# A change to a kernel

A Trainium2 kernel in raw Bass. Each change is traced through the code before it is run; then its result is given, and at the end why.

## The inputs

From the reference program:

~~~python
kernel_name = 'mk_cond_seq_d2_seqx_r8_9f6b7b'
~~~

The reference program's inputs, by name, type and shape:

~~~text
x: float32 [128, 32, 128]
cond_1024: float32 [128, 128]
L0_cond_Wqkv: float32 [128, 384]
L0_cond_bqkv: float32 [384]
L0_cond_Wproj: float32 [128, 128]
L0_cond_bproj: float32 [128]
L0_cond_W1: float32 [128, 512]
L0_cond_b1: float32 [512]
L0_cond_W2: float32 [512, 128]
L0_cond_b2: float32 [128]
L0_cond_Wt: float32 [128, 768]
L0_cond_bt: float32 [768]
L0_cond_g1: float32 [128]
L0_cond_be1: float32 [128]
L0_cond_g2: float32 [128]
L0_cond_be2: float32 [128]
L1_cond_norm1_w: float32 [128]
L1_cond_film1_w: float32 [128, 256]
L1_cond_film1_b: float32 [256]
L1_cond_q_w: float32 [128, 128]
L1_cond_q_b: float32 [128]
L1_cond_k_w: float32 [128, 128]
L1_cond_k_b: float32 [128]
L1_cond_v_w: float32 [128, 128]
L1_cond_v_b: float32 [128]
L1_cond_proj_w: float32 [128, 128]
L1_cond_proj_b: float32 [128]
L1_cond_norm2_w: float32 [128]
L1_cond_film2_w: float32 [128, 256]
L1_cond_film2_b: float32 [256]
L1_cond_mlp_w1: float32 [128, 512]
L1_cond_mlp_b1: float32 [512]
L1_cond_mlp_w2: float32 [512, 128]
L1_cond_mlp_b2: float32 [128]
~~~

## The kernel

This version passes the check below. Parts that the changes do not touch are left out, as marked.

~~~python
from contextlib import ExitStack
import concourse.bass as bass
from concourse import mybir
F32 = mybir.dt.float32
ALU = mybir.AluOpType
ACT = mybir.ActivationFunctionType
AX_X = mybir.AxisListType.X
P = 128
D = 128
NB = 128
L = 32
H, HD = 16, 8
FF = 512
NC = FF // P
TB = P // L
NT = NB * L // P
TG = 4
NG = NT // TG
GB = TG * TB
GN = TG * P
HQ = 4
VW = HD + 1
OW = H * VW
SCALE0 = HD ** -0.5
SCALE1 = D ** -0.5
OFF_BLOCK = -1.0e30
W_NAMES = [("Wt", 6 * D), ("film1", 2 * D), ("film2", 2 * D), ("Wproj", D), ("v1", D), ("proj1", D),
           ("Wqkv", 3 * D), ("W1_0", FF), ("W2_0", FF), ("q1", D), ("k1", D), ("W1_1", FF), ("W2_1", FF)]
W_AT, W_ALL = {}, 0
# ... lines 30 to 32 left out
C_NAMES = [("bt", 6), ("g1", 1), ("be1", 1), ("g2", 1), ("be2", 1), ("bq", 1), ("bk", 1), ("bv", 1), ("b1_0", NC),
           ("n1", 1), ("n2", 1), ("f1b", 2), ("f2b", 2), ("q1b", 1), ("k1b", 1), ("v1b", 1), ("b1_1", NC)]
C_AT, C_ALL = {}, 0
# ... lines 36 to 38 left out
R_NAMES = ["gate0", "gate1", "bproj0", "b2_0", "bproj1", "b2_1"]
def build(nc, x, cond, weights, columns, rows, out):
    with ExitStack() as ctx:
        def sb(name, shape):
            return ctx.enter_context(nc.sbuf_tensor(name, shape, F32))
        def sem(name):
            return ctx.enter_context(nc.semaphore(name))
        gates_d = nc.dram_tensor("gates_scratch", [NB, 2 * D], F32, kind="Internal").ap()
        values_d = nc.dram_tensor("values_scratch", [2, GN, OW], F32, kind="Internal").ap()
        X = sb("X", [P, NT, D])
        gate = sb("gate", [P, NT, 2 * D])
        W = sb("W", [P, W_ALL])
# ... lines 51 to 54 left out
        A, B = sb("A", [D, 4 * NB]), sb("B", [D, 4 * NB])
        t_mul, one_plus = sb("t_mul", [D, NB]), sb("one_plus", [D, 8])
        gate_b = sb("gate_b", [NB, 2 * D])
        vT, wvp, bcol = sb("vT", [D, D]), sb("wvp", [D, D]), sb("bcol", [D, 2, D])
        q_bias, k_bias, r_sums, r_mask = sb("q_bias", [D, 1]), sb("k_bias", [D, HQ]), sb("r_sums", [D, H]), sb("r_mask", [D, HQ])
        ident, mask, minus_half = (
            sb("ident", [P, P]), sb("mask", [P, P]), sb("minus_half", [P, TG]))
        kind = sb("kind", [P, 3, 4 * NG])
        stats, mv = sb("stats", [P, TG, 6]), sb("mv", [P, TG, 2])
        v_sb, mk, rstd, shift = (sb(n, [P, 2, TG]) for n in ("v_sb", "mk", "rstd", "shift"))
# ... lines 65 to 67 left out
        Qs = sb("Qs", [P, 2, GN])
        Vs = sb("Vs", [P, 2, TG * OW])
        Qx = sb("Qx", [P, 2, GB, HQ, L])
        Kx = sb("Kx", [P, 2, HQ, GN])
# ... lines 72 to 74 left out
        Ss, St = sb("Ss", [P, 2, GN]), sb("St", [P, 2, GN])
        PT = sb("PT", [P, TG, GN])
        rden, On, OTs = sb("rden", [P, 2, 2 * H]), sb("On", [P, 2, GN]), sb("OTs", [P, 2, GN])
        xg, yG, gb = sb("xg", [P, 2, GN]), sb("yG", [P, GN]), sb("gb", [P, GN])
        max1, nmax1 = sb("max1", [P, TG]), sb("nmax1", [P, 2, TG])
        den1, rden1 = sb("den1", [P, 2, TG]), sb("rden1", [P, TG])
        gT = Qx[:, :, :, :, :].rearrange("p v (n b) a t -> p v n (b a t)", n=NC)
        bank = [ctx.enter_context(nc.psum_tensor(f"bank{i}", [P, 512], F32)) for i in range(8)]
        hT_ps, y_ps = bank[0], bank[1]
# ... lines 84 to 92 left out
        stats_done, mv_done, v_ready, rstd_ready = sem("stats_done"), sem("mv_done"), sem("v_ready"), sem("rstd_ready")
        pool_chain, dve_chain = sem("pool_chain"), sem("dve_chain")
        xhat_ready, hT_ready, hA_ready, h_ready = (
            sem(n) for n in ("xhat_ready", "hT_ready", "hA_ready", "h_ready"))
        gb_ready, xg_ready, y_ready, y_used, x_updated = (
            sem(n) for n in ("gb_ready", "xg_ready", "y_ready", "y_used", "x_updated"))
# ... lines 99 to 105 left out
            sem(n) for n in ("s_ready", "smax_ready", "st_ready", "pt_ready", "pv_done"))
        s_used = [sem(f"s_used{i}") for i in range(2)]
        rden_ready, o_used, ot_ready, ot_moved = (sem(n) for n in ("rden_ready", "o_used", "ot_ready", "ot_moved"))
        qkv1_ready, qkv1_moved, s1_ready, s1_masked, max1_ready, sm1_ready, p1_ready, p1T_ready, p1T_moved, rden1_ready = (
            sem(n) for n in ("qkv1_ready", "qkv1_moved", "s1_ready", "s1_masked", "max1_ready", "sm1_ready", "p1_ready", "p1T_ready",
                             "p1T_moved", "rden1_ready"))
        u_ready, g_ready = sem("u_ready"), sem("g_ready")
        out_done = sem("out_done")
        def w(name, i=0, n=D):
            at = W_AT[name][0] + i * n
            return W[:, at:at + n]
        def c(name, i=0):
            at = C_AT[name][0] + i
            return col[:, at:at + 1]
        def r(name):
            return row[:, R_NAMES.index(name), :]
        def by_tile(ap):
            return ap.rearrange("p (t d) -> p t d", t=TG)
        def by_seq(ap):
            return ap.rearrange("p (b t) -> p b t", t=L)
        def wait(eng, s, n):
            if not isinstance(n, int) or n > 0:
                eng.wait_ge(s, n)
        def group_steps(eng, step, first=1, turns=3):
            for g in range(first):
                step(g, g % 2)
            with eng.Fori(0, turns) as i:
                step(i * 2 + first, first % 2)
                step(i * 2 + first + 1, (first + 1) % 2)
            for g in range(first + 2 * turns, NG):
                step(g, g % 2)
        def known(g, low, high):
            return not isinstance(g, int) or low <= g < high
        def x_group(gg):
            if isinstance(gg, int):
                g = gg % NG
                return slice(g * TG, (g + 1) * TG)
            return bass.ds(((gg) % NG) * TG, TG)
        def x_tile(gg, t):
            if isinstance(gg, int):
                return slice((gg % NG) * TG + t, (gg % NG) * TG + t + 1)
            return bass.ds((gg % NG) * TG + t, 1)
        def seqs(gg):
            if isinstance(gg, int):
                return slice(gg * GB, (gg + 1) * GB)
            return bass.ds(gg * GB, GB)
        def one(gg):
            return slice(gg, gg + 1) if isinstance(gg, int) else bass.ds(gg, 1)
        block = ctx.enter_context(nc.Block())
        @block.sync
        def _(sp):
# ... lines 157 to 207 left out
            for half in range(2):
                sp.wait_ge(x_updated, 4 * NG + 1 + half)
                tiles = slice(NT - TG + 2 * half, NT - TG + 2 * half + 2)
                sp.dma_start(ov[:, tiles, :], X[:, tiles, :]).then_inc(out_done, 16)
            sp.wait_ge(out_done, 16 * (NG + 1))
        @block.gpsimd
        def _(pool):
            pool.memset(ident[:, :], 0.0)
            pool.memset(minus_half[:, :], -0.5).then_inc(pool_chain, 1)
            pool.wait_ge(pool_chain, 1)
            pool.affine_select(out=ident[:, :], in_=ident[:, :], compare_op=ALU.not_equal, fill=1.0, base=0,
                               pattern=[[-1, P]], channel_multiplier=1).then_inc(consts_ready, 1)
            def power(gg, p):
                pool.wait_ge(v_ready, gg + 1)
                wait(pool, xhat_ready, gg - 1)
                pool.tensor_tensor(rstd[:, p, :], v_sb[:, p, :], minus_half[:, :], ALU.pow).then_inc(pool_chain, 1)
                pool.wait_ge(pool_chain, gg + 2)
                pool.tensor_tensor(shift[:, p, :], mk[:, p, :], rstd[:, p, :], ALU.mult).then_inc(rstd_ready, 1)
            def add_shift(gg, p, phase=0, g=-1):
                pool.wait_ge(hA_ready, gg + 1)
                if phase == 0:
                    wait(pool, qkv_ready, 3 * (g + 1))
                elif phase == 2:
                    pool.wait_ge(qkv1_ready, 3 * (g + 1))
                else:
                    pool.wait_ge(u_ready, NC * ((phase // 2) * NG + g + 1))
                pool.tensor_tensor(by_seq(h[:, p, :]), by_seq(hA[:, p, :]),
                                   B[:, seqs(gg)].unsqueeze(2).broadcast_to([P, GB, L]), ALU.add).then_inc(h_ready, 1)
# ... lines 236 to 241 left out
            def keep(phase, g, p):
                gg = phase * NG + g
                bias = r(["bproj0", "b2_0", "bproj1", "b2_1"][phase]).unsqueeze(1).broadcast_to([P, TG, D])
                wait(pool, x_updated, gg)
                if phase < 2:
                    wait(pool, xg_ready, gg)
                    pool.tensor_tensor(by_tile(gb[:, :]), gate[:, x_group(g), D * phase:D * (phase + 1)], bias,
                                       ALU.mult).then_inc(gb_ready, 1)
                    pool.wait_ge(gb_ready, gg + 1)
                    pool.tensor_tensor(by_tile(xg[:, p, :]), by_tile(gb[:, :]), X[:, x_group(g), :],
                                       ALU.add).then_inc(xg_ready, 1)
                else:
                    pool.tensor_tensor(by_tile(xg[:, p, :]), X[:, x_group(g), :], bias, ALU.add).then_inc(xg_ready, 1)
            def add_gated(phase, g, p):
                gg = phase * NG + g
                pool.wait_ge(y_used, gg + 2)
                at = x_group(g) if isinstance(g, int) else bass.ds((gg + NG) % NG * TG, TG)
                pool.tensor_tensor(X[:, at, :], by_tile(yG[:, :]), by_tile(xg[:, p, :]), ALU.add).then_inc(x_updated, 1)
# ... lines 260 to 270 left out
            def attention0(g, p):
# ... lines 272 to 283 left out
                if first:
# ... lines 285 to 288 left out
                    keep(0, g, p)
            def scale_rows(gg, p):
                pool.wait_ge(rstd_ready, gg + 1)
                if isinstance(gg, int) and gg == 2 * NG + 3:
                    pool.wait_ge(hT_ready, gg)
                else:
                    pool.wait_ge(hT_ready, gg - 1)
                at = x_group(gg % NG) if isinstance(gg, int) else bass.ds(gg % NG * TG, TG)
                pool.tensor_tensor(by_tile(xhat[:, p, :]), X[:, at, :],
                                   rstd[:, p, :].unsqueeze(2).broadcast_to([P, TG, D]), ALU.mult).then_inc(xhat_ready, 1)
            def attention1(g, p):
                power(2 * NG + g + 3, 1 - p)
                scale_rows(2 * NG + g + 3, 1 - p)
                if isinstance(g, int) and g == 0:
                    add_gated(1, 7, 1)
                keep(2, g, p)
                add_shift(2 * NG + g + 2, p, 2, g)
            def mlp(phase):
                def step(g, p):
                    gg = phase * NG + g
                    first = isinstance(g, int) and g == 0
                    if phase == 1 and first:
                        power(gg + 3, 1 - p)
                        pool.wait_ge(gates_in[2], 16 * TB)
                        keep(1, 0, 0)
                        add_gated(0, 7, 1)
                        add_shift(gg + 2, p, phase, g)
                        return
                    if phase == 1 or known(g, 0, 6):
                        add_shift(gg + 2, p, phase, g)
                    if phase == 1 or known(g, 0, 5):
                        power(gg + 3, 1 - p)
                    if phase == 1:
                        add_gated(1, g - 1, 1 - p)
                    keep(phase, g, p)
                return step
# ... lines 325 to 329 left out
        def _(dve):
            links = [0]
            def link(ins):
                links[0] += 1
                ins.then_inc(dve_pre, 1)
                dve.wait_ge(dve_pre, links[0])
# ... lines 336 to 338 left out
            dve.memset(kind[:, 1, 2 * NG:], 0.0)
            dve.memset(kind[:, 2, 0:2 * NG], 1e-5)
            dve.memset(kind[:, 2, 2 * NG:], 1e-6)
            dve.memset(Vs[:, :, :], 1.0)
            link(dve.memset(mask[:, :], OFF_BLOCK))
            for b in range(TB):
                last = dve.memset(mask[L * b:L * (b + 1), L * b:L * (b + 1)], 0.0)
            link(last)
            dve.wait_ge(consts_ready, 1)
            link(dve.tensor_reduce(r_sums[:, :], ident[:, :].rearrange("p (n d) -> p n d", d=HD), AX_X, ALU.add))
            link(dve.tensor_reduce(r_mask[:, :], r_sums[:, :].rearrange("p (a r) -> p r a", a=HQ), AX_X, ALU.add))
            def row_stats(gg, tiles=range(TG)):
                for t in tiles:
                    last = dve.bn_stats(stats[:, t, :], X[:, x_tile(gg, t), :])
                if tiles[-1] == TG - 1:
                    last.then_inc(stats_done, 1)
            def aggregate(gg, p, layer0=False):
                for t in range(TG):
                    last = dve.bn_aggr(mv[:, t, :], stats[:, t, :])
                last.then_inc(mv_done, 1)
                dve.wait_ge(mv_done, gg + 1)
                wait(dve, rstd_ready, gg - 1)
                if layer0:
                    dve.tensor_scalar(mk[:, p, :], mv[:, :, 0], -1.0, None, ALU.mult).then_inc(dve_chain, 1)
                    dve.tensor_scalar(v_sb[:, p, :], mv[:, :, 1], 1e-5, None, ALU.add).then_inc(v_ready, 1)
                    return
                dve.scalar_tensor_tensor(out=sqm[:, :], in0=mv[:, :, 0], scalar=kind[:, 0, one(gg)], in1=mv[:, :, 0],
                                         op0=ALU.mult, op1=ALU.mult).then_inc(dve_chain, 1)
                dve.tensor_scalar(mk[:, p, :], mv[:, :, 0], kind[:, 1, one(gg)], None, ALU.mult)
                dve.wait_ge(dve_chain, gg + 1)
                dve.scalar_tensor_tensor(out=v_sb[:, p, :], in0=sqm[:, :], scalar=kind[:, 2, one(gg)], in1=mv[:, :, 1],
                                         op0=ALU.add, op1=ALU.add).then_inc(v_ready, 1)
            def modulate(gg, p, stats_of=None):
                if stats_of is not None:
                    dve.wait_ge(stats_done, stats_of + 1)
                dve.wait_ge(hT_ready, gg + 1)
                wait(dve, h_ready, gg - 1)
                dve.tensor_tensor(by_seq(hA[:, p, :]), by_seq(hT_ps[:, :]),
                                  A[:, seqs(gg)].unsqueeze(2).broadcast_to([P, GB, L]), ALU.mult).then_inc(hA_ready, 1)
            def update(phase, g, p):
                gg = phase * NG + g
                if phase == 2:
                    dve.wait_ge(p1_ready, g + 1)
                    dve.reciprocal(rden1[:, :], den1[:, p, :]).then_inc(rden1_ready, 1)
                    dve.wait_ge(rden1_ready, g + 1)
                dve.wait_ge(y_ready, gg + 1)
                if phase < 2:
                    dve.wait_ge(x_updated, gg + 1)
                    dve.tensor_tensor(by_tile(yG[:, :]), by_tile(y_ps[:, :]), gate[:, x_group(g), D * phase:D * (phase + 1)],
                                      ALU.mult).then_inc(y_used, 1)
                elif phase == 2:
                    dve.wait_ge(xg_ready, gg + 1)
                    for t in range(TG):
                        last = dve.scalar_tensor_tensor(
                            out=X[:, x_tile(g, t), :], in0=y_ps[:, P * t:P * (t + 1)], scalar=rden1[:, t:t + 1],
                            in1=xg[:, p, P * t:P * (t + 1)], op0=ALU.mult, op1=ALU.add)
                    last.then_inc(x_updated, 1)
                else:
                    dve.wait_ge(xg_ready, gg + 1)
                    dve.tensor_tensor(X[:, x_group(g), :], by_tile(y_ps[:, :]), by_tile(xg[:, p, :]),
                                      ALU.add).then_inc(x_updated, 1)
            def row_max(g, t):
                if t % 2 == 0:
                    dve.wait_ge(s_ready, 4 * g + t + 1)
                    S = bank[4]
                else:
                    dve.wait_ge(s_copied, 2 * g + t // 2 + 1)
                    S = Sc
# ... lines 407 to 416 left out
            def o_bank(half):
                return bank[6 + half][:, 0:2 * OW].rearrange("p (n w) -> p n w", w=VW)
            def invert_sums(g, half):
                dve.wait_ge(pv_done, 4 * g + 2 * half + 2)
                dve.reciprocal(rden[:, half, :].unsqueeze(2), o_bank(half)[:, :, HD:VW]).then_inc(rden_ready, 1)
            def normalise(g, p, half):
                dve.wait_ge(rden_ready, 2 * g + half + 1)
                dve.tensor_tensor(On[:, p, 2 * P * half:2 * P * (half + 1)].rearrange("p (n d) -> p n d", d=HD),
                                  o_bank(half)[:, :, 0:HD], rden[:, half, :].unsqueeze(2).broadcast_to([P, 2 * H, HD]),
                                  ALU.mult).then_inc(o_used, 1)
            def softmax1(g, p, stats_of=None):
                dve.wait_ge(s1_ready, g + 1)
                dve.tensor_tensor(by_tile(Ss[:, p, :]), by_tile(bank[7][:, :]),
                                  mask[:, :].unsqueeze(1).broadcast_to([P, TG, P]), ALU.add).then_inc(s1_masked, 1)
                if stats_of is not None:
                    row_stats(stats_of, (0, 1))
                dve.wait_ge(s1_masked, g + 1)
                dve.tensor_reduce(max1[:, :], by_tile(Ss[:, p, :]), AX_X, ALU.max).then_inc(max1_ready, 1)
                if stats_of is not None:
                    row_stats(stats_of, (2, 3))
                    dve.wait_ge(stats_done, stats_of + 1)
                dve.wait_ge(max1_ready, g + 1)
                dve.tensor_scalar(nmax1[:, p, :], max1[:, :], -SCALE1, None, ALU.mult).then_inc(sm1_ready, 1)
            def first_stats(gg):
                dve.wait_ge(x_in[gg], 16)
                row_stats(gg)
                dve.wait_ge(stats_done, gg + 1)
                aggregate(gg, gg % 2, True)
            dve.wait_ge(condT_ready, 1)
# ... lines 446 to 507 left out
            def attention0(g, p):
# ... lines 509 to 529 left out
                if not first:
                    if p == 0:
                        dve.wait_ge(gates_in[1], 16 * TB)
                    update(0, g - 1, 1 - p)
                if known(g, 0, NG - 1):
                    turn(g + 1, 0)
                    row_max(g + 1, 1)
                if first:
                    dve.wait_ge(gates_in[0], 16 * TB)
            def mlp(phase):
                def step(g, p):
                    gg = phase * NG + g
                    if isinstance(g, int) and g == 0:
                        if phase == 1:
                            invert_sums(7, 1)
                            normalise(7, 1, 1)
                        else:
                            softmax1(7, 1)
                            update(2, 6, 0)
                    first = isinstance(g, int) and g == 0
                    if phase < 3 or known(g, 0, 5):
                        row_stats(gg + 3)
                    if first and phase == 1:
                        dve.wait_ge(stats_done, gg + 4)
                        aggregate(gg + 3, 1)
                        update(0, 7, 1)
                        dve.wait_ge(gates_in[2], 16 * TB)
                        modulate(gg + 2, p)
                    elif phase < 3 or known(g, 0, 5):
                        modulate(gg + 2, p, gg + 3)
                        aggregate(gg + 3, 1 - p)
                    elif g < 6:
                        modulate(gg + 2, p)
                    if first and phase == 3:
                        update(2, 7, 1)
                    elif not first:
                        update(phase, g - 1, 1 - p)
                return step
            def attention1(g, p):
                if known(g, 1, NG):
                    softmax1(g - 1, 1 - p, 2 * NG + g + 3)
                else:
                    row_stats(2 * NG + g + 3)
                    dve.wait_ge(stats_done, 2 * NG + g + 4)
                aggregate(2 * NG + g + 3, 1 - p)
                if isinstance(g, int) and g == 0:
                    update(1, 7, 1)
                if known(g, 2, NG):
                    update(2, g - 2, p)
                modulate(2 * NG + g + 2, p)
            group_steps(dve, attention0)
            group_steps(dve, mlp(1))
            group_steps(dve, attention1, first=2)
            group_steps(dve, mlp(3), turns=2)
            dve.wait_ge(xg_ready, 4 * NG)
            for half in range(2):
                dve.wait_ge(y_ready, 4 * NG + half)
                lo, hi = 2 * half, 2 * half + 2
                dve.tensor_tensor(X[:, NT - TG + lo:NT - TG + hi, :], by_tile(bank[6 + half][:, :])[:, lo:hi, :],
                                  by_tile(xg[:, 1, :])[:, lo:hi, :], ALU.add).then_inc(x_updated, 1)
        @block.scalar
        def _(act):
# ... lines 592 to 599 left out
            def apply(gg, p):
                act.wait_ge(rstd_ready, gg + 1)
                if isinstance(gg, int) and gg == 3 * NG + 3:
                    act.wait_ge(hT_ready, gg)
                else:
                    wait(act, hT_ready, gg - 1)
                for t in range(TG):
                    last = act.activation(xhat[:, p, P * t:P * (t + 1)], X[:, x_tile(gg, t), :], ACT.Identity,
                                          bias=shift[:, p, t:t + 1], scale=rstd[:, p, t:t + 1])
                last.then_inc(xhat_ready, 1)
# ... lines 610 to 635 left out
            def move_o(g, p):
                act.wait_ge(ot_ready, g + 1)
                act.activation(OTs[:, p, :], bank[1][:, :], ACT.Copy).then_inc(ot_moved, 1)
            def gelus(m, p, chunks=range(NC)):
                for n in chunks:
                    act.wait_ge(u_ready, NC * m + n + 1)
                    bias = c("b1_0" if m_layer[0] == 0 else "b1_1", n)
                    act.activation(gT[:, p, n, :], bank[2 + n][:, :], ACT.Gelu, bias=bias).then_inc(g_ready, 1)
# ... lines 644 to 687 left out
            def mlp(phase):
                def step(g, p):
                    m_layer[0] = phase // 2
                    m = (phase // 2) * NG + g
                    first = isinstance(g, int) and g == 0
                    if first and phase == 3:
                        exps1(7, 1)
                        move_p1(7, 1)
                    gelus(m, p, (0, 1))
                    if first and phase == 1:
                        move_o(7, 1)
                    gelus(m, p, (2, 3))
                    if first and phase == 1:
                        apply(NG + 2, 0)
                    if phase < 3 or not isinstance(g, int) or g < 5:
                        apply(phase * NG + g + 3, 1 - p)
                return step
            def exps1(g, p):
                act.wait_ge(sm1_ready, g + 1)
                act.wait_ge(x_updated, 2 * NG + g)
                for t in range(TG):
                    last = act.activation(St[:, p, P * t:P * (t + 1)], Ss[:, p, P * t:P * (t + 1)], ACT.Exp,
                                          scale=SCALE1, bias=nmax1[:, p, t:t + 1], accum_out=den1[:, p, t:t + 1])
                last.then_inc(p1_ready, 1)
            def move_p1(g, p):
                act.wait_ge(p1T_ready, g + 1)
                act.activation(PT[:, p, :], bank[6][:, :], ACT.Copy).then_inc(p1T_moved, 1)
            def move_qkv1(g, p, which):
                if which == 2 and known(g, 2, NG):
                    act.wait_ge(y_ready, 2 * NG + g - 1)
                act.wait_ge(qkv1_ready, 3 * g + which + 1)
                if which == 0:
                    act.activation(Qs[:, p, :], bank[2][:, :], ACT.Identity, bias=c("q1b")).then_inc(qkv1_moved, 1)
                elif which == 1:
                    act.activation(Kx[:, p, 0, :], bank[3][:, :], ACT.Identity, bias=c("k1b")).then_inc(qkv1_moved, 1)
                else:
                    act.activation(Vs[:, p, 0:GN], bank[4][:, :], ACT.Copy).then_inc(qkv1_moved, 1)
            def attention1(g, p):
                first = isinstance(g, int) and g == 0
                move_qkv1(g, p, 0)
                move_qkv1(g, p, 1)
                if not first:
                    exps1(g - 1, 1 - p)
                move_qkv1(g, p, 2)
                if not first:
                    move_p1(g - 1, 1 - p)
            group_steps(act, mlp(1))
            group_steps(act, attention1, first=2)
            group_steps(act, mlp(3), turns=2)
        @block.tensor
        def _(pe):
            pe.wait_ge(consts_ready, 1)
            pe.wait_ge(cond_in, 16)
            pe.transpose(bank[1][:, 0:NB], c_tok[:, :], ident[:, :]).then_inc(condT_ready, 1)
            def rows_T(gg, p):
                pe.wait_ge(xhat_ready, gg + 1)
                wait(pe, hA_ready, gg)
                for t in range(TG):
                    last = pe.transpose(hT_ps[:, P * t:P * (t + 1)], xhat[:, p, P * t:P * (t + 1)], ident[:, :])
                last.then_inc(hT_ready, 1)
# ... lines 748 to 761 left out
            def up(phase, g, p, chunks=range(NC)):
                m = (phase // 2) * NG + g
                pe.wait_ge(h_ready, phase * NG + g + 1)
                for n in chunks:
                    wait(pe, g_ready, NC * (m - 1) + n + 1)
                    last = pe.matmul(bank[2 + n][:, :], w(f"W1_{phase // 2}", n), h[:, p, :], start=True, stop=True)
                    last.then_inc(u_ready, 1)
# ... lines 769 to 876 left out
            def down(phase, g, p, y=(y_ps, y_ps)):
                gg, m = phase * NG + g, (phase // 2) * NG + g
                pe.wait_ge(g_ready, NC * (m + 1))
                if phase == 1:
                    pe.wait_ge(y_used, gg + 1)
                elif y[0] is y_ps:
                    pe.wait_ge(x_updated, gg + 1)
                for t in range(TG):
                    if y[0] is not y_ps and t == TG // 2:
                        last.then_inc(y_ready, 1)
                    for n in range(NC):
                        last = pe.matmul(y[t // 2][:, P * t:P * (t + 1)], gT[:, p, n, P * t:P * (t + 1)],
                                         w(f"W2_{phase // 2}", n), start=(n == 0), stop=(n == NC - 1))
                last.then_inc(y_ready, 1)
            def qkv1(g, p):
                pe.wait_ge(h_ready, 2 * NG + g + 1)
                wait(pe, qkv1_moved, 3 * g)
                pe.matmul(bank[2][:, :], w("q1"), h[:, p, :], start=True, stop=True).then_inc(qkv1_ready, 1)
                pe.matmul(bank[3][:, :], w("k1"), h[:, p, :], start=True, stop=True).then_inc(qkv1_ready, 1)
                for t in range(TG):
                    last = pe.matmul(bank[4][:, P * t:P * (t + 1)], h[:, p, P * t:P * (t + 1)], wvp[:, :],
                                     start=True, stop=True)
                last.then_inc(qkv1_ready, 1)
            def scores1(g, p):
                pe.wait_ge(qkv1_moved, 3 * g + 2)
                wait(pe, s1_masked, g)
                for t in range(TG):
                    at = slice(P * t, P * (t + 1))
                    last = pe.matmul(bank[7][:, at], Qs[:, p, at], Kx[:, p, 0, at], start=True, stop=True)
                last.then_inc(s1_ready, 1)
            def probs_T(g, p):
                pe.wait_ge(p1_ready, g + 1)
                for t in range(TG):
                    last = pe.transpose(bank[6][:, P * t:P * (t + 1)], St[:, p, P * t:P * (t + 1)], ident[:, :])
                last.then_inc(p1T_ready, 1)
            def values1(g, p):
                pe.wait_ge(p1T_moved, g + 1)
                pe.wait_ge(x_updated, 2 * NG + g + 1)
                for t in range(TG):
                    at = slice(P * t, P * (t + 1))
                    last = pe.matmul(y_ps[:, at], PT[:, p, at], Vs[:, p, at], start=True, stop=True)
                last.then_inc(y_ready, 1)
            def mlp(phase):
                def step(g, p):
                    gg = phase * NG + g
                    first = isinstance(g, int) and g == 0
                    if first and phase == 1:
                        output_T(7, 1)
                    elif first:
                        up(phase, g, p, (0, 1))
                        values1(6, 0)
                        up(phase, g, p, (2,))
                        probs_T(7, 1)
                        up(phase, g, p, (3,))
                    elif not (phase == 1 and isinstance(g, int) and g == 1):
                        up(phase, g, p)
                    if first and phase == 1:
                        up(1, 1, 1, (0, 1))
                        project0(7, 1)
                        up(1, 1, 1, (2, 3))
                    if phase < 3 or not isinstance(g, int) or g < 6:
                        rows_T(gg + 2, p)
                    if not first:
                        down(phase, g - 1, 1 - p)
                    elif phase == 3:
                        values1(7, 1)
                return step
            def attention1(g, p):
                first = isinstance(g, int) and g == 0
                if first:
                    pe.wait_ge(g_ready, NC * NG)
                qkv1(g, p)
                if known(g, 2, NG):
                    values1(g - 2, p)
                if first:
                    down(1, 7, 1)
                rows_T(2 * NG + g + 2, p)
                scores1(g, p)
                if known(g, 1, NG):
                    probs_T(g - 1, 1 - p)
            group_steps(pe, mlp(1), first=2)
            group_steps(pe, attention1, first=2)
            group_steps(pe, mlp(3), turns=2)
            down(3, 7, 1, (bank[6], bank[7]))
def kernel(x, cond_1024, L0_cond_Wqkv, L0_cond_bqkv, L0_cond_Wproj, L0_cond_bproj, L0_cond_W1, L0_cond_b1,
# ... lines 962 to 968 left out
    def by_a(m):
        return m.reshape(m.shape[:-1] + (HQ, HQ, HD)).swapaxes(-3, -2).reshape(m.shape)
    def chunks(m):
        return m.reshape(-1, P, m.shape[-1]).swapaxes(0, 1).reshape(P, -1)
# ... lines 973 to 993 left out
    aps = [nc.dram_tensor(n, a.shape, mybir.dt.from_np(a.dtype), kind="ExternalInput").ap() for n, a in arrays.items()]
    out = nc.dram_tensor("out", (NB * L, D), F32, kind="ExternalOutput").ap()
# ... lines 996 to 999 left out
~~~

## The check

Each version is built for the chip and then run in the instruction-level simulator with its race detector on. The run must end, and the outputs must be finite and agree with the reference within bounds. A version can fail by a data race, a semaphore race, a deadlock, NaN or inf, wrong values, a read of memory that it has not written, or a refusal by the build. The simulator fills memory that was never written with NaN and refuses most reads of bytes that still belong to an earlier tile.

## Change 1, to the kernel above

~~~diff
--- before.py
+++ after.py
@@ -23,7 +23,6 @@
 OW = H * VW
 SCALE0 = HD ** -0.5
 SCALE1 = D ** -0.5
-OFF_BLOCK = -1.0e30
 W_NAMES = [("Wt", 6 * D), ("film1", 2 * D), ("film2", 2 * D), ("Wproj", D), ("v1", D), ("proj1", D),
            ("Wqkv", 3 * D), ("W1_0", FF), ("W2_0", FF), ("q1", D), ("k1", D), ("W1_1", FF), ("W2_1", FF)]
 W_AT, W_ALL = {}, 0
@@ -57,8 +56,7 @@
         gate_b = sb("gate_b", [NB, 2 * D])
         vT, wvp, bcol = sb("vT", [D, D]), sb("wvp", [D, D]), sb("bcol", [D, 2, D])
         q_bias, k_bias, r_sums, r_mask = sb("q_bias", [D, 1]), sb("k_bias", [D, HQ]), sb("r_sums", [D, H]), sb("r_mask", [D, HQ])
-        ident, mask, minus_half = (
-            sb("ident", [P, P]), sb("mask", [P, P]), sb("minus_half", [P, TG]))
+        ident, minus_half = sb("ident", [P, P]), sb("minus_half", [P, TG])
         kind = sb("kind", [P, 3, 4 * NG])
         stats, mv = sb("stats", [P, TG, 6]), sb("mv", [P, TG, 2])
         v_sb, mk, rstd, shift = (sb(n, [P, 2, TG]) for n in ("v_sb", "mk", "rstd", "shift"))
@@ -76,8 +74,8 @@
         PT = sb("PT", [P, TG, GN])
         rden, On, OTs = sb("rden", [P, 2, 2 * H]), sb("On", [P, 2, GN]), sb("OTs", [P, 2, GN])
         xg, yG, gb = sb("xg", [P, 2, GN]), sb("yG", [P, GN]), sb("gb", [P, GN])
-        max1, nmax1 = sb("max1", [P, TG]), sb("nmax1", [P, 2, TG])
-        den1, rden1 = sb("den1", [P, 2, TG]), sb("rden1", [P, TG])
+        max1, den1, rden1 = sb("max1", [P, TG]), sb("den1", [P, TG]), sb("rden1", [P, TG])
+        ssq, squares = sb("ssq", [P, 2, TG]), sb("squares", [P, TG, D])
         gT = Qx[:, :, :, :, :].rearrange("p v (n b) a t -> p v n (b a t)", n=NC)
         bank = [ctx.enter_context(nc.psum_tensor(f"bank{i}", [P, 512], F32)) for i in range(8)]
         hT_ps, y_ps = bank[0], bank[1]
@@ -106,9 +104,9 @@
             sem(n) for n in ("s_ready", "smax_ready", "st_ready", "pt_ready", "pv_done"))
         s_used = [sem(f"s_used{i}") for i in range(2)]
         rden_ready, o_used, ot_ready, ot_moved = (sem(n) for n in ("rden_ready", "o_used", "ot_ready", "ot_moved"))
-        qkv1_ready, qkv1_moved, s1_ready, s1_masked, max1_ready, sm1_ready, p1_ready, p1T_ready, p1T_moved, rden1_ready = (
-            sem(n) for n in ("qkv1_ready", "qkv1_moved", "s1_ready", "s1_masked", "max1_ready", "sm1_ready", "p1_ready", "p1T_ready",
-                             "p1T_moved", "rden1_ready"))
+        qkv1_ready, qk1_moved, v1_moved, s1_ready, max1_ready, s1_used, p1_ready, den1_ready, rden1_ready, p1_scaled, pt1_ready, ssq_ready = (
+            sem(n) for n in ("qkv1_ready", "qk1_moved", "v1_moved", "s1_ready", "max1_ready", "s1_used", "p1_ready", "den1_ready",
+                             "rden1_ready", "p1_scaled", "pt1_ready", "ssq_ready"))
         u_ready, g_ready = sem("u_ready"), sem("g_ready")
         out_done = sem("out_done")
         def w(name, i=0, n=D):
@@ -123,6 +121,8 @@
             return ap.rearrange("p (t d) -> p t d", t=TG)
         def by_seq(ap):
             return ap.rearrange("p (b t) -> p b t", t=L)
+        def over_keys(ap):
+            return ap.unsqueeze(2).broadcast_to([P, TG, L])
         def wait(eng, s, n):
             if not isinstance(n, int) or n > 0:
                 eng.wait_ge(s, n)
@@ -217,11 +217,11 @@
             pool.wait_ge(pool_chain, 1)
             pool.affine_select(out=ident[:, :], in_=ident[:, :], compare_op=ALU.not_equal, fill=1.0, base=0,
                                pattern=[[-1, P]], channel_multiplier=1).then_inc(consts_ready, 1)
-            def power(gg, p):
+            def power(gg, p, skipped=0):
                 pool.wait_ge(v_ready, gg + 1)
                 wait(pool, xhat_ready, gg - 1)
                 pool.tensor_tensor(rstd[:, p, :], v_sb[:, p, :], minus_half[:, :], ALU.pow).then_inc(pool_chain, 1)
-                pool.wait_ge(pool_chain, gg + 2)
+                pool.wait_ge(pool_chain, gg + 2 - skipped)
                 pool.tensor_tensor(shift[:, p, :], mk[:, p, :], rstd[:, p, :], ALU.mult).then_inc(rstd_ready, 1)
             def add_shift(gg, p, phase=0, g=-1):
                 pool.wait_ge(hA_ready, gg + 1)
@@ -296,13 +296,17 @@
                 at = x_group(gg % NG) if isinstance(gg, int) else bass.ds(gg % NG * TG, TG)
                 pool.tensor_tensor(by_tile(xhat[:, p, :]), X[:, at, :],
                                    rstd[:, p, :].unsqueeze(2).broadcast_to([P, TG, D]), ALU.mult).then_inc(xhat_ready, 1)
+            def power1(gg, p):
+                pool.wait_ge(v_ready, gg + 1)
+                wait(pool, xhat_ready, gg - 1)
+                pool.tensor_tensor(rstd[:, p, :], v_sb[:, p, :], minus_half[:, :], ALU.pow).then_inc(rstd_ready, 1)
             def attention1(g, p):
-                power(2 * NG + g + 3, 1 - p)
-                scale_rows(2 * NG + g + 3, 1 - p)
                 if isinstance(g, int) and g == 0:
                     add_gated(1, 7, 1)
+                power1(2 * NG + g + 3, 1 - p)
+                scale_rows(2 * NG + g + 3, 1 - p)
+                add_shift(2 * NG + g + 2, p, 2, g)
                 keep(2, g, p)
-                add_shift(2 * NG + g + 2, p, 2, g)
             def mlp(phase):
                 def step(g, p):
                     gg = phase * NG + g
@@ -316,8 +320,10 @@
                         return
                     if phase == 1 or known(g, 0, 6):
                         add_shift(gg + 2, p, phase, g)
-                    if phase == 1 or known(g, 0, 5):
+                    if phase == 1:
                         power(gg + 3, 1 - p)
+                    elif known(g, 0, 5):
+                        power(gg + 3, 1 - p, NG)
                     if phase == 1:
                         add_gated(1, g - 1, 1 - p)
                     keep(phase, g, p)
@@ -339,11 +345,7 @@
             dve.memset(kind[:, 1, 2 * NG:], 0.0)
             dve.memset(kind[:, 2, 0:2 * NG], 1e-5)
             dve.memset(kind[:, 2, 2 * NG:], 1e-6)
-            dve.memset(Vs[:, :, :], 1.0)
-            link(dve.memset(mask[:, :], OFF_BLOCK))
-            for b in range(TB):
-                last = dve.memset(mask[L * b:L * (b + 1), L * b:L * (b + 1)], 0.0)
-            link(last)
+            link(dve.memset(Vs[:, :, :], 1.0))
             dve.wait_ge(consts_ready, 1)
             link(dve.tensor_reduce(r_sums[:, :], ident[:, :].rearrange("p (n d) -> p n d", d=HD), AX_X, ALU.add))
             link(dve.tensor_reduce(r_mask[:, :], r_sums[:, :].rearrange("p (a r) -> p r a", a=HQ), AX_X, ALU.add))
@@ -352,11 +354,11 @@
                     last = dve.bn_stats(stats[:, t, :], X[:, x_tile(gg, t), :])
                 if tiles[-1] == TG - 1:
                     last.then_inc(stats_done, 1)
-            def aggregate(gg, p, layer0=False):
+            def aggregate(gg, p, layer0=False, skipped=0):
                 for t in range(TG):
                     last = dve.bn_aggr(mv[:, t, :], stats[:, t, :])
                 last.then_inc(mv_done, 1)
-                dve.wait_ge(mv_done, gg + 1)
+                dve.wait_ge(mv_done, gg + 1 - skipped)
                 wait(dve, rstd_ready, gg - 1)
                 if layer0:
                     dve.tensor_scalar(mk[:, p, :], mv[:, :, 0], -1.0, None, ALU.mult).then_inc(dve_chain, 1)
@@ -365,7 +367,7 @@
                 dve.scalar_tensor_tensor(out=sqm[:, :], in0=mv[:, :, 0], scalar=kind[:, 0, one(gg)], in1=mv[:, :, 0],
                                          op0=ALU.mult, op1=ALU.mult).then_inc(dve_chain, 1)
                 dve.tensor_scalar(mk[:, p, :], mv[:, :, 0], kind[:, 1, one(gg)], None, ALU.mult)
-                dve.wait_ge(dve_chain, gg + 1)
+                dve.wait_ge(dve_chain, gg + 1 - skipped)
                 dve.scalar_tensor_tensor(out=v_sb[:, p, :], in0=sqm[:, :], scalar=kind[:, 2, one(gg)], in1=mv[:, :, 1],
                                          op0=ALU.add, op1=ALU.add).then_inc(v_ready, 1)
             def modulate(gg, p, stats_of=None):
@@ -377,22 +379,11 @@
                                   A[:, seqs(gg)].unsqueeze(2).broadcast_to([P, GB, L]), ALU.mult).then_inc(hA_ready, 1)
             def update(phase, g, p):
                 gg = phase * NG + g
-                if phase == 2:
-                    dve.wait_ge(p1_ready, g + 1)
-                    dve.reciprocal(rden1[:, :], den1[:, p, :]).then_inc(rden1_ready, 1)
-                    dve.wait_ge(rden1_ready, g + 1)
                 dve.wait_ge(y_ready, gg + 1)
                 if phase < 2:
                     dve.wait_ge(x_updated, gg + 1)
                     dve.tensor_tensor(by_tile(yG[:, :]), by_tile(y_ps[:, :]), gate[:, x_group(g), D * phase:D * (phase + 1)],
                                       ALU.mult).then_inc(y_used, 1)
-                elif phase == 2:
-                    dve.wait_ge(xg_ready, gg + 1)
-                    for t in range(TG):
-                        last = dve.scalar_tensor_tensor(
-                            out=X[:, x_tile(g, t), :], in0=y_ps[:, P * t:P * (t + 1)], scalar=rden1[:, t:t + 1],
-                            in1=xg[:, p, P * t:P * (t + 1)], op0=ALU.mult, op1=ALU.add)
-                    last.then_inc(x_updated, 1)
                 else:
                     dve.wait_ge(xg_ready, gg + 1)
                     dve.tensor_tensor(X[:, x_group(g), :], by_tile(y_ps[:, :]), by_tile(xg[:, p, :]),
@@ -424,19 +415,33 @@
                 dve.tensor_tensor(On[:, p, 2 * P * half:2 * P * (half + 1)].rearrange("p (n d) -> p n d", d=HD),
                                   o_bank(half)[:, :, 0:HD], rden[:, half, :].unsqueeze(2).broadcast_to([P, 2 * H, HD]),
                                   ALU.mult).then_inc(o_used, 1)
-            def softmax1(g, p, stats_of=None):
+            def softmax1(g, p):
                 dve.wait_ge(s1_ready, g + 1)
-                dve.tensor_tensor(by_tile(Ss[:, p, :]), by_tile(bank[7][:, :]),
-                                  mask[:, :].unsqueeze(1).broadcast_to([P, TG, P]), ALU.add).then_inc(s1_masked, 1)
-                if stats_of is not None:
-                    row_stats(stats_of, (0, 1))
-                dve.wait_ge(s1_masked, g + 1)
-                dve.tensor_reduce(max1[:, :], by_tile(Ss[:, p, :]), AX_X, ALU.max).then_inc(max1_ready, 1)
-                if stats_of is not None:
-                    row_stats(stats_of, (2, 3))
-                    dve.wait_ge(stats_done, stats_of + 1)
+                dve.tensor_reduce(max1[:, :], by_seq(bank[7][:, 0:P]), AX_X, ALU.max).then_inc(max1_ready, 1)
                 dve.wait_ge(max1_ready, g + 1)
-                dve.tensor_scalar(nmax1[:, p, :], max1[:, :], -SCALE1, None, ALU.mult).then_inc(sm1_ready, 1)
+                dve.tensor_tensor(by_seq(Ss[:, p, 0:P]), by_seq(bank[7][:, 0:P]), over_keys(max1[:, :]),
+                                  ALU.subtract).then_inc(s1_used, 1)
+            def normalise1(g, p):
+                dve.wait_ge(p1_ready, g + 1)
+                dve.tensor_reduce(den1[:, :], by_seq(St[:, p, 0:P]), AX_X, ALU.add).then_inc(den1_ready, 1)
+                dve.wait_ge(den1_ready, g + 1)
+                dve.reciprocal(rden1[:, :], den1[:, :]).then_inc(rden1_ready, 1)
+                dve.wait_ge(rden1_ready, g + 1)
+                dve.tensor_tensor(by_seq(St[:, p, P:2 * P]), by_seq(St[:, p, 0:P]), over_keys(rden1[:, :]),
+                                  ALU.mult).then_inc(p1_scaled, 1)
+                dve.wait_ge(p1_scaled, g + 1)
+                if known(g, 2, NG):
+                    dve.wait_ge(y_ready, 2 * NG + g - 1)
+                dve.transpose(PT[:, p, 0:P], St[:, p, P:2 * P]).then_inc(pt1_ready, 1)
+            def move_v1(g, p):
+                dve.wait_ge(qkv1_ready, 3 * g + 3)
+                if known(g, 2, NG):
+                    dve.wait_ge(y_ready, 2 * NG + g - 1)
+                dve.tensor_copy(Vs[:, p, 0:GN], bank[4][:, :]).then_inc(v1_moved, 1)
+            def mean_square(gg, p):
+                dve.wait_ge(ssq_ready, gg - 2 * NG - 2)
+                wait(dve, rstd_ready, gg - 1)
+                dve.tensor_scalar(v_sb[:, p, :], ssq[:, p, :], 1.0 / D, 1e-6, ALU.mult, ALU.add).then_inc(v_ready, 1)
             def first_stats(gg):
                 dve.wait_ge(x_in[gg], 16)
                 row_stats(gg)
@@ -539,12 +544,14 @@
             def mlp(phase):
                 def step(g, p):
                     gg = phase * NG + g
+                    skipped = 0 if phase == 1 else NG
                     if isinstance(g, int) and g == 0:
                         if phase == 1:
                             invert_sums(7, 1)
                             normalise(7, 1, 1)
                         else:
                             softmax1(7, 1)
+                            normalise1(7, 1)
                             update(2, 6, 0)
                     first = isinstance(g, int) and g == 0
                     if phase < 3 or known(g, 0, 5):
@@ -556,8 +563,8 @@
                         dve.wait_ge(gates_in[2], 16 * TB)
                         modulate(gg + 2, p)
                     elif phase < 3 or known(g, 0, 5):
-                        modulate(gg + 2, p, gg + 3)
-                        aggregate(gg + 3, 1 - p)
+                        modulate(gg + 2, p, gg + 3 - skipped)
+                        aggregate(gg + 3, 1 - p, False, skipped)
                     elif g < 6:
                         modulate(gg + 2, p)
                     if first and phase == 3:
@@ -566,17 +573,19 @@
                         update(phase, g - 1, 1 - p)
                 return step
             def attention1(g, p):
-                if known(g, 1, NG):
-                    softmax1(g - 1, 1 - p, 2 * NG + g + 3)
-                else:
-                    row_stats(2 * NG + g + 3)
-                    dve.wait_ge(stats_done, 2 * NG + g + 4)
-                aggregate(2 * NG + g + 3, 1 - p)
-                if isinstance(g, int) and g == 0:
+                first = isinstance(g, int) and g == 0
+                if not first:
+                    softmax1(g - 1, 1 - p)
+                    normalise1(g - 1, 1 - p)
+                move_v1(g, p)
+                if first:
+                    mean_square(2 * NG + g + 3, 1 - p)
                     update(1, 7, 1)
+                modulate(2 * NG + g + 2, p)
+                if not first:
+                    mean_square(2 * NG + g + 3, 1 - p)
                 if known(g, 2, NG):
                     update(2, g - 2, p)
-                modulate(2 * NG + g + 2, p)
             group_steps(dve, attention0)
             group_steps(dve, mlp(1))
             group_steps(dve, attention1, first=2)
@@ -692,7 +701,6 @@
                     first = isinstance(g, int) and g == 0
                     if first and phase == 3:
                         exps1(7, 1)
-                        move_p1(7, 1)
                     gelus(m, p, (0, 1))
                     if first and phase == 1:
                         move_o(7, 1)
@@ -703,34 +711,32 @@
                         apply(phase * NG + g + 3, 1 - p)
                 return step
             def exps1(g, p):
-                act.wait_ge(sm1_ready, g + 1)
-                act.wait_ge(x_updated, 2 * NG + g)
-                for t in range(TG):
-                    last = act.activation(St[:, p, P * t:P * (t + 1)], Ss[:, p, P * t:P * (t + 1)], ACT.Exp,
-                                          scale=SCALE1, bias=nmax1[:, p, t:t + 1], accum_out=den1[:, p, t:t + 1])
-                last.then_inc(p1_ready, 1)
-            def move_p1(g, p):
-                act.wait_ge(p1T_ready, g + 1)
-                act.activation(PT[:, p, :], bank[6][:, :], ACT.Copy).then_inc(p1T_moved, 1)
-            def move_qkv1(g, p, which):
-                if which == 2 and known(g, 2, NG):
-                    act.wait_ge(y_ready, 2 * NG + g - 1)
+                act.wait_ge(s1_used, g + 1)
+                if known(g, 2, NG):
+                    act.wait_ge(pt1_ready, g - 1)
+                act.activation(St[:, p, 0:P], Ss[:, p, 0:P], ACT.Exp, scale=SCALE1).then_inc(p1_ready, 1)
+            def sum_squares(gg, p, tiles):
+                if tiles[0] == 0:
+                    act.wait_ge(x_updated, gg - NG + 2)
+                    act.wait_ge(v_ready, gg - 1)
+                for t in tiles:
+                    last = act.activation(squares[:, t, :], X[:, x_tile(gg, t), :], ACT.Square, accum_out=ssq[:, p, t:t + 1])
+                if tiles[-1] == TG - 1:
+                    last.then_inc(ssq_ready, 1)
+            def move_qk1(g, p, which):
                 act.wait_ge(qkv1_ready, 3 * g + which + 1)
                 if which == 0:
-                    act.activation(Qs[:, p, :], bank[2][:, :], ACT.Identity, bias=c("q1b")).then_inc(qkv1_moved, 1)
-                elif which == 1:
-                    act.activation(Kx[:, p, 0, :], bank[3][:, :], ACT.Identity, bias=c("k1b")).then_inc(qkv1_moved, 1)
+                    act.activation(Qs[:, p, :], bank[2][:, :], ACT.Identity, bias=c("q1b")).then_inc(qk1_moved, 1)
                 else:
-                    act.activation(Vs[:, p, 0:GN], bank[4][:, :], ACT.Copy).then_inc(qkv1_moved, 1)
+                    act.activation(Kx[:, p, 0, :], bank[3][:, :], ACT.Identity, bias=c("k1b")).then_inc(qk1_moved, 1)
             def attention1(g, p):
                 first = isinstance(g, int) and g == 0
-                move_qkv1(g, p, 0)
-                move_qkv1(g, p, 1)
                 if not first:
                     exps1(g - 1, 1 - p)
-                move_qkv1(g, p, 2)
-                if not first:
-                    move_p1(g - 1, 1 - p)
+                sum_squares(2 * NG + g + 3, 1 - p, (0, 1))
+                move_qk1(g, p, 0)
+                move_qk1(g, p, 1)
+                sum_squares(2 * NG + g + 3, 1 - p, (2, 3))
             group_steps(act, mlp(1))
             group_steps(act, attention1, first=2)
             group_steps(act, mlp(3), turns=2)
@@ -890,31 +896,32 @@
                 last.then_inc(y_ready, 1)
             def qkv1(g, p):
                 pe.wait_ge(h_ready, 2 * NG + g + 1)
-                wait(pe, qkv1_moved, 3 * g)
+                wait(pe, qk1_moved, 2 * g)
                 pe.matmul(bank[2][:, :], w("q1"), h[:, p, :], start=True, stop=True).then_inc(qkv1_ready, 1)
                 pe.matmul(bank[3][:, :], w("k1"), h[:, p, :], start=True, stop=True).then_inc(qkv1_ready, 1)
+                wait(pe, v1_moved, g)
                 for t in range(TG):
                     last = pe.matmul(bank[4][:, P * t:P * (t + 1)], h[:, p, P * t:P * (t + 1)], wvp[:, :],
                                      start=True, stop=True)
                 last.then_inc(qkv1_ready, 1)
             def scores1(g, p):
-                pe.wait_ge(qkv1_moved, 3 * g + 2)
-                wait(pe, s1_masked, g)
+                pe.wait_ge(qk1_moved, 2 * g + 2)
+                wait(pe, s1_used, g)
                 for t in range(TG):
-                    at = slice(P * t, P * (t + 1))
-                    last = pe.matmul(bank[7][:, at], Qs[:, p, at], Kx[:, p, 0, at], start=True, stop=True)
+                    for b in range(TB):
+                        at = slice(P * t + L * b, P * t + L * (b + 1))
+                        last = pe.matmul(bank[7][L * b:L * (b + 1), L * t:L * (t + 1)], Qs[:, p, at], Kx[:, p, 0, at],
+                                         start=True, stop=True)
                 last.then_inc(s1_ready, 1)
-            def probs_T(g, p):
-                pe.wait_ge(p1_ready, g + 1)
-                for t in range(TG):
-                    last = pe.transpose(bank[6][:, P * t:P * (t + 1)], St[:, p, P * t:P * (t + 1)], ident[:, :])
-                last.then_inc(p1T_ready, 1)
             def values1(g, p):
-                pe.wait_ge(p1T_moved, g + 1)
+                pe.wait_ge(pt1_ready, g + 1)
+                pe.wait_ge(v1_moved, g + 1)
                 pe.wait_ge(x_updated, 2 * NG + g + 1)
                 for t in range(TG):
-                    at = slice(P * t, P * (t + 1))
-                    last = pe.matmul(y_ps[:, at], PT[:, p, at], Vs[:, p, at], start=True, stop=True)
+                    for b in range(TB):
+                        rows_of = slice(L * b, L * (b + 1))
+                        last = pe.matmul(y_ps[rows_of, P * t:P * (t + 1)], PT[rows_of, p, L * t:L * (t + 1)],
+                                         Vs[rows_of, p, P * t:P * (t + 1)], start=True, stop=True)
                 last.then_inc(y_ready, 1)
             def mlp(phase):
                 def step(g, p):
@@ -925,9 +932,7 @@
                     elif first:
                         up(phase, g, p, (0, 1))
                         values1(6, 0)
-                        up(phase, g, p, (2,))
-                        probs_T(7, 1)
-                        up(phase, g, p, (3,))
+                        up(phase, g, p, (2, 3))
                     elif not (phase == 1 and isinstance(g, int) and g == 1):
                         up(phase, g, p)
                     if first and phase == 1:
@@ -946,14 +951,12 @@
                 if first:
                     pe.wait_ge(g_ready, NC * NG)
                 qkv1(g, p)
-                if known(g, 2, NG):
-                    values1(g - 2, p)
                 if first:
                     down(1, 7, 1)
                 rows_T(2 * NG + g + 2, p)
+                if known(g, 2, NG):
+                    values1(g - 2, p)
                 scores1(g, p)
-                if known(g, 1, NG):
-                    probs_T(g - 1, 1 - p)
             group_steps(pe, mlp(1), first=2)
             group_steps(pe, attention1, first=2)
             group_steps(pe, mlp(3), turns=2)
~~~

### Trace

1. The hunks in order.
 - `OFF_BLOCK` and `mask` go.
 - `nmax1` goes, `den1` loses its second slot, and `ssq` [P,2,4] and `squares` [P,4,128] arrive.
 - The layer 1 semaphores are renamed: `qk1_moved`, `v1_moved`, `s1_used`, `den1_ready`, `p1_scaled`, `pt1_ready`, `ssq_ready`.
 - `over_keys` is added.
 - `power` takes `skipped`; `power1` is added; Pool's `attention1` is reordered.
 - The DVE preamble drops the mask links; `aggregate` takes `skipped`.
 - `update(2)` uses the plain add. `softmax1` works on bank 7 columns 0:128. `normalise1`, `move_v1` and `mean_square` are new.
 - ACT loses `move_p1` and gains `sum_squares`; `move_qk1` covers banks 2 and 3.
 - PE: `qkv1` waits `v1_moved`, `scores1` and `values1` run in 32-blocks, `probs_T` (bank 6) goes, `values1` moves after `rows_T`.

2. Space and names. `squares` adds 2048 bytes per partition and `mask` returns 512, a small growth. attention0, row_max, turn, exps and other parts are left out, so whether an unseen line uses a removed name or a literal `dve_pre` count cannot be checked; no printed line does.

3. Skipped counters. `stats_done`, `mv_done` and `dve_chain` get one increment per gg from 0 to 18, which is 19; attention1 (gg 19 to 26) adds none. At phase 3, g=0, gg+3=27: `mv_done` waits for 27+1-8=20, the 20th. `modulate(gg + 2, p, gg + 3 - skipped)` waits `stats_done` 20, the same. `pool_chain` is 1+19 before it, and `power(27)` waits 27+2-8=21. At gg=31 the three DVE waits are 24 and Pool's is 25. All agree. `v_ready` and `rstd_ready` still count every gg, through `mean_square` and `power1`.

4. `x_updated` offset. `update(0,0)` waits `x_updated` 1 before anything printed adds to it, and the output waits 4*NG+1 for index 31's first half, so the count after index k is k+2. `sum_squares` at gg=19 waits 13, index 11, group 3 in phase 1: right. At gg=24 it waits 18, index 16, group 0 after phase 2; `update(2,0)` runs at DVE step 2 and the wait at ACT step 5. At gg=26 it waits index 18, DVE step 4.

5. Is `ssq` reused safely? `act.wait_ge(v_ready, gg - 1)` means index gg-2 has been consumed. `mean_square(19)` waits `ssq_ready` 1, and `rstd_ready` 18 frees `v_sb[p]`.

6. `squares` has one slot, written every step by ACT. Is step g's write ordered after step g-1's? ACT at step g first runs `exps1(g-1)`, which waits `s1_used` g. DVE gives that in `softmax1(g-1)` at its step g, after its step g-1 passed `mean_square`, which waited for step g-1's `ssq_ready`. So all four earlier writes have finished.

7. Scores layout. `bank[7][L*b:L*(b+1), L*t:L*(t+1)]` gets Q[128,32]ᵀK[128,32]: partition 32b+i is query i of sequence b, columns 32t are its keys in tile t. All 16 blocks cover the 128x128 area. Each is one `start=True, stop=True` matmul, so clearing bits for its quadrant loses no sum. `by_seq` gives [P,4,32], and max1 [P,4] matches `over_keys`. No off-block score exists, so no mask is needed. The subtract has one PSUM and one SBUF input, both from partition 0.

8. Transpose. `dve.transpose(PT[:, p, 0:P], St[:, p, P:2 * P])` covers 128x128. The Trainium skill's VectorE page states that this gives independently transposed 32x32 blocks, not one full transpose. That is what is wanted: PT[32b+key, 32t+query]. `values1` then has lhsT [32 keys, 32 queries] and rhs Vs[32 keys, 128], giving [32 queries, 128] at `y_ps[rows_of, ...]`. Division by the sum occurred in `normalise1`, so the plain add in `update(2)` is right.

9. Are the tile positions legal? Inputs and output start at 0, 32, 64 or 96. The Trainium skill's TensorE page allows these for rows and columns. The tiles are (32b,32b): row tiles differ, but so do output quadrants. The PSUM page reports measured collisions between row tiles in one bank × quadrant; it also quotes a broader vendor warning naming the bank. Two blocks in one quadrant share b, hence one row tile. The measured condition is not met; the broader warning leaves a residual risk.

10. `St`, `Ss`, `PT` reuse. `exps1(g)` waits `pt1_ready` g-1, so `normalise1(g-2)` is over. `softmax1(g)` overwrites Ss[p] after DVE waited `p1_ready` g-1. `normalise1(g)` waits `y_ready` 2NG+g-1, which is `values1(g-2)`, freeing PT[p]. In the loop g-1 begins at 1, where the waits are 0 and 16, both already met. Each DVE read-after-write has its wait: `max1_ready`, `den1_ready`, `rden1_ready`, `p1_scaled`.

11. `Qs` and `Kx`: `move_qk1(g)` follows `exps1(g-1)`, whose `s1_used` g implies `scores1(g-1)` ended, so slot p from g-2 is free. `Vs`: `move_v1(g)` waits `values1(g-2)` and `values1(g)` waits `v1_moved` g+1.

12. Bank 4 at the change to phase 3: `up(3,0,(2,3))` writes it, and its g_ready wait covers only layer 0. Could DVE still be in `move_v1(7)`? Before it PE runs `values1(6,0)`, waiting `x_updated` 23, index 21, `update(2,5)`. DVE issues that in step 7 after `move_v1(7)`, and VectorE is strict FIFO. Ordered. Banks 2 and 3 are covered by `scores1(7)` waiting `qk1_moved` 16.

13. Deadlock, step 0. PE: qkv1(0), down(1,7), rows_T(18), scores1(0). DVE: move_v1(0) on `qkv1_ready` 3, mean_square(19) on ACT's squares, update(1,7) on `y_ready` 16, modulate(18). Pool: add_gated(1,7), power1(19), scale_rows(19) on `hT_ready` 19, add_shift(18), keep. ACT needs `v_ready` 18 (phase 1) and `qkv1_ready`. Every wait points backward.

14. Step 2. PE qkv1(2) needs h 19 (add_shift(18), Pool step 0), then rows_T(20) needs xhat 21 (Pool step 1), then values1(0) needs `pt1_ready` 1 (DVE step 1) and `x_updated` 17 (index 15). DVE: softmax1(1), normalise1(1) on ACT's exps1(1), move_v1(2) on `y_ready` 17, modulate(20), mean_square(21), update(2,0) with keep(2,0). No cycle. A middle step g has the same shape, values1(g-2) needing update(2,g-3) from DVE step g-1.

15. Tail. DVE phase 3 first: softmax1(7), normalise1(7) on `y_ready` 22 (values1(5), PE step 7) and ACT's exps1(7), update(2,6) on values1(6). PE: values1(6) needs `pt1_ready` 7 from DVE step 7; values1(7) needs `x_updated` 24, index 22, then update(2,7). Closes. `down(3,7)` into banks 6 and 7 comes after values1(7), which had `pt1_ready` 8, hence after softmax1(7)'s reads.

16. Pool reorder: `add_shift` still waits `qkv1_ready` 3(g+1) for h[p]; `keep(2,g)` waits index 2NG+g-2 for xg[p]. `power1` omits shift, and `scale_rows` reads only rstd. `ssq`/D + 1e-6 is mean square plus epsilon; `kind[:, 1, 2 * NG:]` of 0.0 shows that layer 1 subtracts no mean.

17. Weighing. No fault is found in counts, layout or waits. The riskiest new access is the single-slot `squares` with bank 4's change of reader; `ssq_ready` before `s1_used`, and `values1(6)`'s `x_updated` wait, close them. What remains is the row-tiled matmuls sharing bank 1, and unseen lines. The forecast is that this version passes.

Verdict before the run: it passes the check (chance of passing: 80 in 100).

### Result

The version failed with a data race.

~~~text
RaceCondition: Single-core race (core 0)
READ(xg) without proper synchronization with prior op WRITE(xg) which is Pool instruction #131, but this READ is only synchronized with Pool instructions through #130.
Prior Instruction I-585 :  PL TensorTensor wait:S[gb_ready]>=16 out=[dt.float32@xg_set+512:[[1024, 128], [1, 512]]] in=[dt.float32@gb_set:[[512, 128], [1, 512]], dt.float32@X_set+3584:[[4096, 128], [1, 512]]] op=AluOpType.add  update:S[xg_ready]++1
Current Instruction I-587 :  PL TensorTensor wait:S[y_used]>=17 out=[dt.float32@X_set+3584:[[4096, 128], [1, 512]]] in=[dt.float32@yG_set:[[512, 128], [1, 512]], dt.float32@xg_set+512:[[1024, 128], [1, 512]]] op=AluOpType.add  update:S[x_updated]++1
~~~

## Why change 1 failed

Another version passed the same check. Against the failing version:

~~~diff
--- before.py
+++ after.py
@@ -302,6 +302,7 @@
                 pool.tensor_tensor(rstd[:, p, :], v_sb[:, p, :], minus_half[:, :], ALU.pow).then_inc(rstd_ready, 1)
             def attention1(g, p):
                 if isinstance(g, int) and g == 0:
+                    pool.wait_ge(xg_ready, 2 * NG)
                     add_gated(1, 7, 1)
                 power1(2 * NG + g + 3, 1 - p)
                 scale_rows(2 * NG + g + 3, 1 - p)
@@ -913,10 +914,11 @@
                         last = pe.matmul(bank[7][L * b:L * (b + 1), L * t:L * (t + 1)], Qs[:, p, at], Kx[:, p, 0, at],
                                          start=True, stop=True)
                 last.then_inc(s1_ready, 1)
-            def values1(g, p):
+            def wait_values1(g):
                 pe.wait_ge(pt1_ready, g + 1)
                 pe.wait_ge(v1_moved, g + 1)
                 pe.wait_ge(x_updated, 2 * NG + g + 1)
+            def values1(p):
                 for t in range(TG):
                     for b in range(TB):
                         rows_of = slice(L * b, L * (b + 1))
@@ -931,7 +933,8 @@
                         output_T(7, 1)
                     elif first:
                         up(phase, g, p, (0, 1))
-                        values1(6, 0)
+                        wait_values1(6)
+                        values1(0)
                         up(phase, g, p, (2, 3))
                     elif not (phase == 1 and isinstance(g, int) and g == 1):
                         up(phase, g, p)
@@ -944,7 +947,8 @@
                     if not first:
                         down(phase, g - 1, 1 - p)
                     elif phase == 3:
-                        values1(7, 1)
+                        wait_values1(7)
+                        values1(1)
                 return step
             def attention1(g, p):
                 first = isinstance(g, int) and g == 0
@@ -955,8 +959,10 @@
                     down(1, 7, 1)
                 rows_T(2 * NG + g + 2, p)
                 if known(g, 2, NG):
-                    values1(g - 2, p)
+                    wait_values1(g - 2)
                 scores1(g, p)
+                if known(g, 2, NG):
+                    values1(p)
             group_steps(pe, mlp(1), first=2)
             group_steps(pe, attention1, first=2)
             group_steps(pe, mlp(3), turns=2)
~~~

The message names both ends. I-585 waits `gb_ready` 16 and writes xg at +512, slot 1: it is the add of `keep(1, 7, 1)`, the last in Pool's `mlp(1)`. I-587 waits `y_used` 17 and reads the same bytes into X at 3584, group 7: it is `add_gated(1, 7, 1)`.

In the earlier kernel `power(19)` stood between them. Its pow came after the keep, and `pool.wait_ge(pool_chain, gg + 2)` waited for that pow, so Pool was synchronised beyond #131. Change 1 puts `add_gated` first, ahead of every such wait. It also replaces `power` with `power1`, which has no `pool_chain` wait, but the `rstd_ready` wait in `scale_rows` still waits for the pow of `power1` and would have covered a read placed after it; the move is what exposes the read.

`y_used` 17 cannot stand in. `update(1, 7)` waits `y_ready` 16 and `x_updated` 16, and the latter is met by `add_gated(1, 6)`, issued before the keep. The 130 is likely the `gb` multiply, reached through `gb_ready` 16.

The deciding rule, as the message shows: an earlier Pool write needs a wait that covers it, or an explicit drain, before a Pool read of the same bytes.

`pool.wait_ge(xg_ready, 2 * NG)` waits for 16, which only this keep's add can complete; that cures it. The diff's other hunks only split `values1` and move its matmuls on PE; they do not touch xg or Pool.

Chip (not run): both operands start at partition 0, so each core reads what it wrote itself. The Trainium skill's GPSIMD page warns of partitions written by another core, so harm is unclear.

The trace in hindsight. Step 16 fell short. Under "Pool reorder" it checked the waits of `add_shift` and `keep` and noted that "`power1` omits shift", but did not check the moved `add_gated`, which now runs before any wait on a Pool instruction that follows the keep's multiply. Step 13 wrote the new order down, "add_gated(1,7), power1(19)", and tested it only for deadlock. Nobody asked what orders `xg[:, 1]` between the end of `mlp(1)` and this read; program order on Pool was taken as enough.

The printed code showed it: `mlp(1)` ends with `keep(phase, g, p)`, and `add_gated` holds only `pool.wait_ge(y_used, gg + 2)`. The other printed calls are covered. `add_gated(1, g-1)` follows `power`, and `add_gated(0, 7, 1)` follows `keep(1, 0, 0)`, which waits `xg_ready` 8.

Step 17's "No fault is found in counts, layout or waits" is therefore false. The closing places it named, `squares` and bank 4, are not in the message.

To carry over. When a change moves a Pool instruction ahead of a helper or drops a wait on Pool's own semaphore, list each buffer that the moved instruction reads and find a remaining wait that covers the Pool write of those bytes.
